# A change to a kernel

A Trainium2 kernel in raw Bass. Each change is traced through the code before it is run; then its result is given, and at the end why.

## The inputs

From the reference program:

~~~python
kernel_name = 'mk_adaln_d2_jaxref_r4_8c1d48'
~~~

The reference program's inputs, by name, type and shape:

~~~text
L0_attn_x: float32 [8, 512, 256]
L0_attn_wq: float32 [256, 256]
L0_attn_wk: float32 [256, 256]
L0_attn_wv: float32 [256, 256]
L0_attn_wproj: float32 [256, 256]
L0_attn_g_rms: float32 [16]
L0_ffn_w1_w: float32 [1024, 256]
L0_ffn_w1_s: float32 [1024]
L0_ffn_w2_w: float32 [1024, 256]
L0_ffn_w2_s: float32 [1024]
L0_ffn_h1_w: float32 [1024, 1024]
L0_ffn_h1_s: float32 [1024]
L0_ffn_h2_w: float32 [1024, 1024]
L0_ffn_h2_s: float32 [1024]
L0_ffn_w3_w: float32 [256, 1024]
L0_ffn_w3_s: float32 [256]
L0_c: float32 [8, 256]
L0_wmod: float32 [256, 1536]
L1_attn_Wq: float32 [16, 256, 16]
L1_attn_bq: float32 [16, 16]
L1_attn_Wk: float32 [16, 256, 16]
L1_attn_bk: float32 [16, 16]
L1_attn_Wv: float32 [16, 256, 16]
L1_attn_bv: float32 [16, 16]
L1_attn_Wo: float32 [16, 16, 256]
L1_attn_bo: float32 [16, 256]
L1_attn_gate: float32 [16]
L1_ffn_ln_g: float32 [256]
L1_ffn_ln_b: float32 [256]
L1_ffn_attn_w: float32 [256, 256]
L1_ffn_attn_b: float32 [256]
L1_ffn_gate_w: float32 [256, 8]
L1_ffn_w1: float32 [8, 256, 1024]
L1_ffn_b1: float32 [8, 1024]
L1_ffn_w2: float32 [8, 1024, 256]
L1_ffn_b2: float32 [8, 256]
L1_ffn_next_w: float32 [256, 256]
L1_ffn_next_b: float32 [256]
L1_c: float32 [8, 256]
L1_wmod: float32 [256, 1536]
~~~

## The kernel

This version passes the check below. Parts that the changes do not touch are left out, as marked.

~~~python
import math
from contextlib import ExitStack
import concourse.bass as bass
import numpy as np
from concourse import mybir
F32 = mybir.dt.float32
F16 = mybir.dt.float16
ACT = mybir.ActivationFunctionType
ALU = mybir.AluOpType
AX = mybir.AxisListType.X
B, T, C, H, HD = 8, 512, 256, 16, 16
TT = T // 128
FT = C // 128
HG = 4
NG = H // HG
EPS = 1e-5
WS = 64.0
# ... lines 18 to 43 left out
        self.first = static and b == 0
# ... lines 45 to 77 left out
    def sem(name):
        taken.append(nc.alloc_semaphore(name=prefix + name))
        return taken[-1]
    ctx.callback(cleared)
    return sem
def attention(nc, layer, d, keep):
# ... lines 84 to 87 left out
    with ExitStack() as ctx:
        pre = f"A{layer}_"
        sb = lambda n, s, t=F32: ctx.enter_context(nc.sbuf_tensor(pre + n, s, t))
        pb = lambda n, s, t=F32: ctx.enter_context(nc.psum_tensor(pre + n, s, t))
        sem = phase_semaphores(nc, ctx, pre)
# ... lines 93 to 97 left out
        mv = sb("mv", [128, TT, 2])
        fence = sb("fence", [128, 1])
        ve = sb("ve", [128, TT])
        lnr = sb("lnr", [128, 3, TT])
        rstd = sb("rstd", [128, TT])
        xn = sb("xn", [128, TT, C])
# ... lines 104 to 125 left out
        KT = [sb(f"KT{k}", [128, H // 2, T], F16) for k in range(2)]
        QaT = [sb(f"QaT{k}", [128, H // 2, T], F16) for k in range(2)]
        QT = [sb(f"QT{k}", [128, 2, T], F16) for k in range(2)]
        V = [sb(f"V{k}", [128, TT, H, 32]) for k in range(2)]
# ... lines 130 to 135 left out
        yT = None if L0 else sb("yT", [128, FT, T])
        ysq = None if L0 else sb("ysq", [128, C])
        ST = pb("ST", [128, 2, 2, T])
        SM = pb("SM", [128, 2, T])
        AV = pb("AV", [128, T])
        X = pb("X", [128, T])
# ... lines 142 to 149 left out
        bns, agg, ve_s, ln_s, guess, newton, xn_s = (sem(n) for n in ("bns", "agg", "ve", "ln", "guess", "newton", "xn"))
# ... lines 151 to 507 left out
        def _(pe):
# ... lines 509 to 515 left out
            def body(k):
                b = k.b
                n = b + 1
                def job(name):
# ... lines 520 to 562 left out
                    elif kind[0] == "Y":
                        g0 = int(kind[1])
                        pe.wait_ge(y_copied, ((b - 1) if g0 == 3 else b) * NG + (g0 + 1))
                        for tt in range(TT):
                            ins = nc.tensor.transpose(X[:, tt * 128:tt * 128 + 128],
                                                      ysb[:, tt * 128:tt * 128 + 128], id32[:, :])
                    elif kind[0] == "P":
                        f = int(kind[1])
                        f_ = slice(f * 128, f * 128 + 128)
                        ins = product(X[:, :], [(wp_h[:, c, f_], wp_l[:, c, f_], yTh[:, c, :], yTl[:, c, :])
                                                for c in range(FT)])
                    ins.then_inc(job_done, 1)
                def values(gg, half, par, count):
# ... lines 576 to 578 left out
                    for st in range(2):
                        for j in range(HG):
                            ins = nc.tensor.matmul(AV[32 * j:32 * j + 32, :], V[par][:, 2 * half + st, gg * HG + j, :],
# ... lines 582 to 584 left out
                def scores(g, u):
# ... lines 586 to 590 left out
                    for a in range(2):
                        r = slice(BLK * a, BLK * a + QROWS)
                        ins = nc.tensor.matmul(ST[:, u % 2, a, :], KT[k.par][r, 2 * g + pair, o:o + 128],
# ... lines 594 to 628 left out
def setup(nc, d, keep):
    with ExitStack() as ctx:
        sb = lambda n, s, t=F32: ctx.enter_context(nc.sbuf_tensor("S_" + n, s, t))
        sem = phase_semaphores(nc, ctx, "S_")
# ... lines 633 to 637 left out
        MP = ctx.enter_context(nc.psum_tensor("S_MP", [128, 2, 12, B], F32))
        wm_ld, c_ld = [sem("wm0"), sem("wm1")], sem("c_ld")
        ones_s, ident, silu, mm, moved, gated = (sem(n) for n in ("ones", "ident", "silu", "mm", "moved", "gated"))
# ... lines 641 to 660 left out
        def _(pe):
            pe.wait_ge(silu, 1)
            for l in range(2):
                pe.wait_ge(wm_ld[l], 16)
                for m in range(12):
                    for k in range(FT):
                        ins = nc.tensor.matmul(MP[:, l, m, :], wm[:, l, k, m * 128:m * 128 + 128], cs[:, l, k, :],
# ... lines 668 to 700 left out
HM = HID // 128
HS = 64.0
BLOCKS = 3 * HM + FT
def mlp0(nc, d, keep):
    table = mlp_slots()
    with ExitStack() as ctx:
        sb = lambda n, s, t=F32: ctx.enter_context(nc.sbuf_tensor("B_" + n, s, t))
        pb = lambda n, s, t=F32: ctx.enter_context(nc.psum_tensor("B_" + n, s, t))
        sem = phase_semaphores(nc, ctx, "B_")
        xT = [sb(f"xT{k}", [128, FT, T]) for k in range(2)]
        xo = sb("xo", [128, FT, T])
        xtok, xn, otok = sb("xtok", [128, TT, C]), sb("xn", [128, TT, C]), sb("otok", [128, TT, C])
        cur, gcur = sb("cur", [128, 12]), sb("gcur", [128, 12])
        gs = sb("gs", [128, FT])
        st6, mv, fence = sb("st6", [128, TT, 6]), sb("mv", [128, TT, 2]), sb("fence", [128, 1])
        ve, lnr, rstd = sb("ve", [128, TT]), sb("lnr", [128, 3, TT]), sb("rstd", [128, TT])
# ... lines 717 to 728 left out
        af = sb("af", [128, 3, T])
        uf = sb("uf", [128, 2, T])
        Hh = [sb(f"Hh{k}", [128, HM, T], F16) for k in range(2)]
        Hl = [sb(f"Hl{k}", [128, HM, T], F16) for k in range(2)]
        PA, PD, X = pb("PA", [128, 4, T]), pb("PD", [128, 2, T]), pb("X", [128, T])
# ... lines 734 to 736 left out
        x_ld = [sem(f"x_ld{k}") for k in range(2)]
        ot_st = sem("ot_st")
        row_mm, row_s, row_st = sem("row_mm"), sem("row"), sem("row_st")
        bns, agg, ve_s, ln_s, guess, newton, xn_s = (sem(n) for n in ("bns", "agg", "ve", "ln", "guess", "newton", "xn"))
# ... lines 741 to 743 left out
        high, split = sem("high"), sem("split")
# ... lines 745 to 788 left out
        def _(act):
# ... lines 790 to 792 left out
            def body(k):
                b = k.b
                for s in range(BLOCKS):
# ... lines 796 to 821 left out
                    if k.att and s < NA:
# ... lines 823 to 828 left out
                        which, m = (0, s) if s < HM else (2, s - HM) if s < 2 * HM else (3, s - 2 * HM)
                        nc.scalar.activation(af[:, s % 3, :], PA[:, s % 4, :], ACT.Silu if s < HM else ACT.Gelu,
                                             scale=sv[:, which, m:m + 1]).then_inc(a_out, 1)
# ... lines 832 to 916 left out
        def _(pe):
# ... lines 918 to 927 left out
            def gemm(out, name, cols, m, kts, xh, xl, lows, start, stop):
                for kt in kts:
                    ops = [(w(name, cols, kt, m), xh(kt)), (w(name, cols, kt, m), xl(kt))]
                    if lows:
                        ops.append((w(name, cols, kt, m, True), xh(kt)))
                    for n_, (a, c) in enumerate(ops):
                        ins = nc.tensor.matmul(out, a, c, start=start and kt == 0 and n_ == 0,
                                               stop=stop and kt == kts[-1] and n_ == len(ops) - 1)
                return ins
            def one_pass(k, lows):
                b = k.b
                n = b + 1
                def job(name):
# ... lines 941 to 943 left out
                    if name[:2] == "TB":
                        pe.wait_ge(xn_s, (n + 1) * TT)
                        for tt in range(TT):
                            ins = nc.tensor.transpose(X[:, tt * 128:tt * 128 + 128], xn[:, tt, i * 128:i * 128 + 128],
                                                      id32[:, :])
                    else:
# ... lines 950 to 954 left out
                        for a in range(2):
                            for f in range(FT):
                                o = (a * FT + f) * 128
                                tt = 2 * i + a
                                ins = nc.tensor.transpose(X[:, o:o + 128], src[:, f, tt * 128:tt * 128 + 128],
                                                          id32[:, :])
                    ins.then_inc(job_done, 1)
                for s in range(BLOCKS + 1):
                    if k.att and s < HM:
# ... lines 964 to 967 left out
                        xh, xl = (lambda kt: hh[k.par][:, kt, :]), (lambda kt: hl[k.par][:, kt, :])
# ... lines 969 to 972 left out
                    elif k.att:
# ... lines 974 to 994 left out
                        if nxt_first:
                            finish(k, of, s, lows)
                    if s in k.slot:
                        job(k.slot[s])
            def finish(k, of, s_, lows):
                out, name, cols, m, lay, done = of(s_)
                if m == 0:
                    pe.wait_ge(split, NA * k.b + (HM * lay + HM))
                src = lay % 2
                gemm(out, name, cols, m, range(HM - 2, HM), lambda kt: Hh[src][:, kt, :],
                     lambda kt: Hl[src][:, kt, :], lows, False, True).then_inc(done, 1)
# ... lines 1006 to 1013 left out
            run_batches(pe, table, body)
E8 = 8
# ... lines 1016 to 1023 stand in the diff
        sb = lambda n, s, t=F32: ctx.enter_context(nc.sbuf_tensor("D_" + n, s, t))
        pb = lambda n, s, t=F32: ctx.enter_context(nc.psum_tensor("D_" + n, s, t))
        sem = phase_semaphores(nc, ctx, "D_")
        nsum, rinv = sb("nsum", [128, H]), sb("rinv", [128, H])
# ... lines 1028 to 1040 stand in the diff
        eh = [sb(f"eh{k}", [128, 2, FT * HID], F16) for k in range(2)]
        el = [sb(f"el{k}", [128, 2, FT * HID], F16) for k in range(2)]
        yT = [sb(f"yT{k}", [128, FT, 2, EH]) for k in range(2)]
# ... lines 1044 to 1060 stand in the diff
        PA, PW, X = pb("PA", [128, 4, T]), pb("PW", [128, 2, T]), pb("X", [128, 2, T])
# ... lines 1062 to 1077 stand in the diff
        w2_mm, y2_s, y2_out, y2_low = sem("w2_mm"), sem("y2_s"), sem("y2_out"), sem("y2_low")
        n_mm, of_s, og_s, x4_s, o_st = sem("n_mm"), sem("of"), sem("og"), sem("x4"), sem("o_st")
        block = ctx.enter_context(nc.Block())
# ... lines 1081 to 1086 left out
        def _(sp):
# ... lines 1088 to 1091 left out
            def load_x(e):
                if e >= 2:
                    sp.wait_ge(y_low, FT * (e - 1))
                q0, q1, t_ = halves(e)
                for f in range(FT):
                    for a, q in enumerate((q0, q1)):
                        sp.dma_start(yT[e % 2][:, f, a, :], d["y"][q, f * 128:f * 128 + 128, t_]).then_inc(y_ld[e % 2], 16)
                if e >= 2:
                    sp.wait_ge(x3_s, 2 * (e - 1))
                for a, q in enumerate((q0, q1)):
                    sp.dma_start(x2t[e % 2][:, 2 * a:2 * a + 2, :], d["x2_tok"][q, t_, :].rearrange("(t p) c -> p t c", p=128)
                                 ).then_inc(x_ld[e % 2], 16)
            def load_rows(j):
                if j >= 3:
                    sp.wait_ge(x4_s, 2 * (2 * (j - 3) + 2))
                for a, q in enumerate((j, j + 4)):
                    sp.dma_start(rows[j % 3][:, a, :, :].rearrange("p a c -> p (a c)"),
                                 d["modrow"][q, 4:12, :].rearrange("a p -> (a p)").partition_broadcast(128)
                                 ).then_inc(r_ld[j % 3], 16)
            sp.dma_start(hsel[:, :, :], d["head_of"]).then_inc(c_ld[0], 16)
            sp.dma_start(gates[:, :], d["gate"].partition_broadcast(128)).then_inc(c_ld[1], 16)
            sp.dma_start(bo[:, :], d["bo"]).then_inc(c_ld[2], 16)
# ... lines 1114 to 1127 stand in the diff
                n = b + 2
                if n < E8:
                    if n >= 2:
# ... lines 1131 to 1134 left out
                if m is not None:
                    q0, q1, t_ = halves(m)
                    for q_, q in enumerate((q0, q1)):
                        sp.wait_ge(x4_s, 2 * m + q_ + 1)
                        sp.dma_start(d["out"][q, t_, :].rearrange("(t p) c -> p t c", p=128),
                                     xo[:, 2 * q_:2 * q_ + 2, :]).then_inc(o_st, 16)
                if n < E8:
                    load_w(n, 1)
            bodies(body)
            sp.wait_ge(o_st, 32 * E8)
        @block.gpsimd
# ... lines 1146 to 1175 stand in the diff
                    for f in range(FT):
                        pool.wait_ge(g_high, FT * a + f + 1)
# ... lines 1178 to 1199 stand in the diff
        @block.scalar
# ... lines 1201 to 1207 stand in the diff
            act.wait_ge(bT_mm, 1)
            for f in range(FT):
                nc.scalar.activation(wsm[:, 0, f, :], wsm[:, 0, f, :], ACT.Copy, scale=gsc[:, f:f + 1]).then_inc(cw_sc, 1)
                nc.scalar.activation(wsm[:, 1, f, :], wsm[:, 1, f, :], ACT.Copy, scale=vec[:, 0, f:f + 1]).then_inc(cw_sc, 1)
# ... lines 1212 to 1217 stand in the diff
                    act.wait_ge(y_sc, FT * e + f + 1)
                    nc.scalar.activation(yh[:, f, :], yT[e % 2][:, f, :, :].rearrange("p a t -> p (a t)"), ACT.Copy
                                         ).then_inc(y_high, 1)
            def weights(e, half):
                act.wait_ge(w_ld[half], 16 * (e + 1))
                if e >= 2:
                    if half == 0:
                        act.wait_ge(a_mm, NA * (e - 1))
                    else:
                        act.wait_ge(w2_mm, FT * (e - 1))
                for c in range(2):
                    o = c * HID
                    nc.scalar.activation(eh[e % 2][:, half, o:o + HID], w_st[:, half, o:o + HID], ACT.Copy, scale=WS
                                         ).then_inc(e_high, 1)
            def gelus(a, ss):
# ... lines 1233 to 1248 stand in the diff
                    for f in range(FT):
                        act.wait_ge(gf_s, FT * a + f + 1)
                        nc.scalar.activation(gh[:, f, :], gf[:, f, :], ACT.Copy).then_inc(g_high, 1)
                if e is not None:
                    weights(e, 0)
                if m is not None:
                    for f in range(FT):
                        act.wait_ge(w2_mm, FT * m + f + 1)
                        if m >= 1:
                            act.wait_ge(y2_low, FT * (m - 1) + f + 1)
                            act.wait_ge(n_mm, 2 * m)
                        sc = 1 / (WS * HS)
                        bias = eb[:, m, HM + f:HM + f + 1]
                        nc.scalar.activation(y2f[:, f, :], PW[:, f, :], ACT.Identity, bias=bias, scale=sc).then_inc(y2_s, 1)
                        nc.scalar.activation(y2h[:, f, :], PW[:, f, :], ACT.Identity, bias=bias, scale=sc).then_inc(y2_out, 1)
                if a is not None:
                    gelus(a, (0, 1))
                if m is not None:
                    for q in range(2):
                        act.wait_ge(n_mm, 2 * m + q + 1)
                        if m >= 1:
                            act.wait_ge(o_st, 32 * m)
# ... lines 1271 to 1277 stand in the diff
                        if e >= 1:
                            act.wait_ge(gf_s, FT * (e - 1) + f + 1)
# ... lines 1280 to 1296 stand in the diff
        @block.vector
        def _(dve):
            dve.wait_ge(c_ld[1], 16)
            nc.vector.tensor_scalar(gates[:, :], gates[:, :], 0.0, 1.0, ALU.max, ALU.min).then_inc(ninv, 1)
            dve.wait_ge(c_ld[3], 16)
# ... lines 1302 to 1308 stand in the diff
                nc.vector.tensor_tensor(selw[:, 1, f, :], hsel[:, f, :], gates[:, :], ALU.mult).then_inc(gsel, 1)
            dve.wait_ge(gsel, 2)
            nc.vector.tensor_reduce(gsc[:, :], selw[:, 1, :, :], AX, ALU.add).then_inc(gsel, 1)
            dve.wait_ge(root, 1)
            nc.vector.tensor_reduce(nsum[:, :].rearrange("p (g j) -> p g j", j=HG),
                                    keep["norm2"][:, :, :].rearrange("p (b g) (t j) -> p g j b t", g=NG, j=HG),
                                    mybir.AxisListType.XY, ALU.add).then_inc(nred, 1)
            dve.wait_ge(ntot, 1)
            nc.vector.tensor_scalar(rinv[:, :], X[:, 0, 0:H], 1.0 / (B * T), 1e-5, ALU.mult, ALU.max).then_inc(ninv, 1)
            dve.wait_ge(ninv, 4)
            nc.vector.reciprocal(rinv[:, :], rinv[:, :]).then_inc(ninv, 1)
            dve.wait_ge(ninv, 5)
            for f in range(FT):
# ... lines 1322 to 1335 stand in the diff
                                           in1=wsh[:, :, :, :].rearrange("p a k n -> p (a k n)"),
                                           op0=ALU.mult, op1=ALU.subtract).then_inc(cw_low, 1)
            def weights(e, half):
                for c in range(2):
                    o = c * HID
                    dve.wait_ge(e_high, 4 * e + 2 * half + c + 1)
                    nc.vector.scalar_tensor_tensor(out=el[e % 2][:, half, o:o + HID], in0=w_st[:, half, o:o + HID],
                                                   scalar=WS, in1=eh[e % 2][:, half, o:o + HID],
                                                   op0=ALU.mult, op1=ALU.subtract).then_inc(e_low, 1)
            def statistics(src, nth, ready):
                for tt in range(TT):
                    ready(tt)
                    nc.vector.bn_stats(st6[:, tt, :], src[:, tt, :]).then_inc(bns, 1)
                dve.wait_ge(bns, TT * (nth + 1))
                nc.vector.memset(fence[:, :], 0.0)
# ... lines 1351 to 1383 stand in the diff
                        j = e // 2
# ... lines 1385 to 1397 stand in the diff
                    for tt in range(TT):
                        nc.vector.scalar_tensor_tensor(out=ht[:, tt, :], in0=x3[e % 3][:, tt, :], scalar=mv[:, tt, 0:1],
                                                       in1=R[:, tt // 2, CB, :], op0=ALU.subtract, op1=ALU.mult
                                                       ).then_inc(u_s, 1)
                    for tt in range(TT):
                        dve.wait_ge(u_s, TT * e + tt + 1)
                        nc.vector.scalar_tensor_tensor(out=ht[:, tt, :], in0=ht[:, tt, :], scalar=rstd[:, tt:tt + 1],
                                                       in1=R[:, tt // 2, SB, :], op0=ALU.mult, op1=ALU.add).then_inc(h_s, 1)
                if a is not None:
                    splits(a, (0, 1))
                if e is not None:
                    statistics(ht, 2 * e + 1, lambda tt: dve.wait_ge(h_s, TT * e + tt + 1))
                    if e >= 1:
                        dve.wait_ge(td_mm, FT * e)
                    for tt in range(TT):
# ... lines 1413 to 1440 stand in the diff
                for kt in range(FT):
# ... lines 1442 to 1467 stand in the diff
                    if s == 0:
                        pe.wait_ge(g_low, FT * (a + 1))
                        pe.wait_ge(e_low, 4 * a + 2)
                    t = NA * a + s
                    if t >= 4:
                        pe.wait_ge(a_out, t - 3)
                    w = lambda t_: lambda kt: t_[a % 2][:, 0, kt * HID + s * 128:kt * HID + s * 128 + 128]
                    product(PA[:, s % 4, :], w(eh), w(el), lambda kt: gh[:, kt, :], lambda kt: gl[:, kt, :]).then_inc(a_mm, 1)
            def second(m, c):
                if c == 0:
                    pe.wait_ge(e_low, 4 * m + 4)
                    if m >= 1:
                        pe.wait_ge(of_s, 2 * m)
                pe.wait_ge(split, NA * m + 2 * c + 2)
                for f in range(FT):
                    w = lambda t_: lambda kt: t_[m % 2][:, 1, kt * C + f * 128:kt * C + f * 128 + 128]
                    ins = product(PW[:, f, :], w(eh), w(el), lambda kt: Hh[:, kt, :], lambda kt: Hl[:, kt, :],
                                  range(2 * c, 2 * c + 2), c == 0, c == 3)
                    if c == 3:
                        ins.then_inc(w2_mm, 1)
# ... lines 1488 to 1494 stand in the diff
                    pe.wait_ge(gf_s, FT * (e - 1) + q + 1)
# ... lines 1496 to 1504 stand in the diff
                    pe.wait_ge(free, 2 * e + f + 1)
                    for tt in range(TT):
                        ins = nc.tensor.transpose(X[:, f, tt * 128:tt * 128 + 128], src[:, tt, f * 128:f * 128 + 128], id32[:, :])
                    ins.then_inc(done, 1)
            def gate(e):
                for f in range(FT):
                    pe.wait_ge(h2_low, FT * (e + 1))
                    w = lambda t_: lambda kt: t_[:, 1, kt, f * 128:f * 128 + 128]
                    product(X[:, f, :], w(wsh), w(wsl), lambda kt: h2h[:, kt, :], lambda kt: h2l[:, kt, :]).then_inc(g_mm, 1)
            def body(b, e, a, m):
# ... lines 1515 to 1538 stand in the diff
        sb = lambda n, s, t=F32: ctx.enter_context(nc.sbuf_tensor(n, s, t))
        keep = {"id32": sb("id32", [128, 128]), "id16": sb("id16", [128, 128], F16),
                "mod": sb("mod", [128, 2, B, 12]),
                "norm2": sb("norm2", [128, B * NG, H])}
# ... lines 1543 to 1551 left out
def kernel(**inputs):
# ... lines 1553 to 1559 left out
    def rows(w):
# ... lines 1561 to 1604 left out
~~~

## The check

Each version is built for the chip and then run in the instruction-level simulator with its race detector on. The run must end, and the outputs must be finite and agree with the reference within bounds. A version can fail by a data race, a semaphore race, a deadlock, NaN or inf, wrong values, a read of memory that it has not written, or a refusal by the build. The simulator fills memory that was never written with NaN and refuses most reads of bytes that still belong to an earlier tile.

## Change 1, to the kernel above

~~~diff
--- before.py
+++ after.py
@@ -1016,8 +1016,6 @@
 EH = T // 2
 NROWS = 4
 GA, SB, CB, GB = range(NROWS)
-I32 = mybir.dt.int32
-STEPS = 12
 def experts(nc, d, keep):
     NA = HM
     with ExitStack() as ctx:
@@ -1028,13 +1026,12 @@
         hsel, gates, selw = sb("hsel", [128, FT, H]), sb("gates", [128, H]), sb("selw", [128, 2, FT, H])
         rsc, gsc = sb("rsc", [128, FT]), sb("gsc", [128, FT])
         ones = sb("ones", [128, 128])
-        bo, gcol, gcolB = sb("bo", [H, C]), sb("gcol", [H, 1]), sb("gcolB", [H, 128])
-        bobr = sb("bobr", [128, C])
+        bo, gcol = sb("bo", [H, C]), sb("gcol", [H, 1])
         wsm = sb("wsm", [128, 3, FT, C])
         wsh, wsl = sb("wsh", [128, 3, FT, C], F16), sb("wsl", [128, 3, FT, C], F16)
         vec = sb("vec", [128, 3, FT])
         bT = sb("bT", [128, FT])
-        nbf, nbl, nb2 = sb("nbf", [1, C]), sb("nbl", [1, C], F16), sb("nb2", [2, C], F16)
+        rowf, rowl, row2 = sb("rowf", [1, 2, C]), sb("rowl", [1, 2, C], F16), sb("row2", [2, 2, C], F16)
         ones2 = sb("ones2", [2, 128], F16)
         eb = sb("eb", [128, E8, HM + FT])
         w_st = sb("w_st", [128, 2, FT * HID])
@@ -1044,17 +1041,17 @@
         yh, yl = sb("yh", [128, FT, T], F16), sb("yl", [128, FT, T], F16)
         x2t = [sb(f"x2t{k}", [128, TT, C]) for k in range(2)]
         rows = [sb(f"rows{k}", [128, 2, NROWS, C]) for k in range(3)]
-        gab = [sb(f"gab{k}", [128, 2, C]) for k in range(2)]
         x3 = [sb(f"x3{k}", [128, TT, C]) for k in range(3)]
         st6, mv, fence = sb("st6", [128, TT, 6]), sb("mv", [128, TT, 2]), sb("fence", [128, 1])
-        ve, ri, rt = sb("ve", [128, TT]), sb("ri", [128, TT], I32), sb("rt", [128, TT])
+        ve, r0, rt = sb("ve", [128, TT]), sb("r0", [128, TT]), sb("rt", [128, TT])
+        power = sb("power", [128, TT])
         rstd = sb("rstd", [128, TT])
         ht, xn = sb("ht", [128, TT, C]), sb("xn", [128, TT, C])
         hTb = sb("hTb", [128, FT, T])
         h2h, h2l = sb("h2h", [128, FT, T], F16), sb("h2l", [128, FT, T], F16)
         gf = sb("gf", [128, FT, T])
         gh, gl = sb("gh", [128, FT, T], F16), sb("gl", [128, FT, T], F16)
-        af = sb("af", [128, 2, T])
+        af = sb("af", [128, 4, T])
         Hh, Hl = sb("Hh", [128, HM, T], F16), sb("Hl", [128, HM, T], F16)
         y2f, y2h, y2l = sb("y2f", [128, FT, T]), sb("y2h", [128, FT, T], F16), sb("y2l", [128, FT, T], F16)
         xo = sb("xo", [128, TT, C])
@@ -1062,16 +1059,15 @@
         c_ld = [sem(f"c_ld{k}") for k in range(8)]
         root, nred, ntot, ninv, nsel, gsel = (sem(n) for n in ("root", "nred", "ntot", "ninv", "nsel", "gsel"))
         gcol_s, bsum, bob_s, bT_mm, bT_s = (sem(n) for n in ("gcol", "bsum", "bob_s", "bT_mm", "bT"))
-        nb_high, nb_low, nb_ld = sem("nb_high"), sem("nb_low"), sem("nb_ld")
+        row_high, row_low, row_ld = sem("row_high"), sem("row_low"), sem("row_ld")
         cw_sc, cw_high, cw_low, ones_s = sem("cw_sc"), sem("cw_high"), sem("cw_low"), sem("ones_s")
         w_ld = [sem(f"w_ld{k}") for k in range(2)]
         y_ld = [sem(f"y_ld{k}") for k in range(2)]
         x_ld = [sem(f"x_ld{k}") for k in range(2)]
         r_ld = [sem(f"r_ld{k}") for k in range(3)]
         e_high, e_low = sem("e_high"), sem("e_low")
-        y_sc, y_high, y_low, gab_s, x2g_s, z_mm, z_sc, x3_s = (sem(n) for n in ("y_sc", "y_high", "y_low", "gab", "x2g",
-                                                                               "z_mm", "z_sc", "x3"))
-        bns, agg, newton, u_s, h_s, xn_s = (sem(n) for n in ("bns", "agg", "newton", "u", "h", "xn"))
+        y_sc, y_high, y_low, z_mm, z_sc, x3_s = (sem(n) for n in ("y_sc", "y_high", "y_low", "z_mm", "z_sc", "x3"))
+        bns, agg, ve_s, guess, newton, u_s, h_s, xn_s = (sem(n) for n in ("bns", "agg", "ve", "guess", "newton", "u", "h", "xn"))
         th_mm, th_out, td_mm, h2_high, h2_low = (sem(n) for n in ("th_mm", "th_out", "td_mm", "h2_high", "h2_low"))
         g_mm, gf_s, g_high, g_low = (sem(n) for n in ("g_mm", "gf", "g_high", "g_low"))
         a_mm, a_out, high, split = sem("a_mm"), sem("a_out"), sem("high"), sem("split")
@@ -1114,14 +1110,14 @@
             sp.dma_start(gcol[:, :], d["gate"].unsqueeze(1)).then_inc(c_ld[3], 16)
             sp.dma_start(wsm[:, :, :, :], d["w_small"].rearrange("a (k p) n -> p a k n", p=128)).then_inc(c_ld[4], 16)
             sp.dma_start(vec[:, :, :], d["vec"].rearrange("a p f -> p a f")).then_inc(c_ld[5], 16)
-            sp.dma_start(nbf[:, :], d["next_b"].unsqueeze(0)).then_inc(c_ld[7], 16)
+            sp.dma_start(rowf[:, 1, :], d["next_b"].unsqueeze(0)).then_inc(c_ld[7], 16)
             load_x(0)
             load_rows(0)
             load_w(0, 0)
             load_w(0, 1)
             sp.dma_start(eb[:, :, :], d["eb"].rearrange("e p f -> p e f")).then_inc(c_ld[6], 16)
-            sp.wait_ge(nb_low, 1)
-            sp.dma_start(nb2[1:2, :], nbl[:, :]).then_inc(nb_ld, 16)
+            sp.wait_ge(row_low, 1)
+            sp.dma_start(row2[1:2, :, :], rowl[:, :, :]).then_inc(row_ld, 16)
             load_x(1)
             load_rows(1)
             def body(b, e, a, m):
@@ -1146,30 +1142,26 @@
         def _(pool):
             nc.gpsimd.memset(ones[:, :], 1.0).then_inc(ones_s, 1)
             nc.gpsimd.memset(ones2[:, :], 1.0).then_inc(ones_s, 1)
+            nc.gpsimd.memset(power[:, :], -0.5).then_inc(ones_s, 1)
+            pool.wait_ge(ones_s, 3)
             def prepare(e):
-                if e == 0:
-                    pool.wait_ge(nsel, 3)
-                pool.wait_ge(y_ld[e % 2], 64 * (e // 2 + 1))
-                for f in range(FT):
-                    v = yT[e % 2][:, f, :, :]
-                    nc.gpsimd.tensor_scalar(v, v, rsc[:, f:f + 1], None, ALU.mult).then_inc(y_sc, 1)
-                j = e // 2
-                if e % 2 == 0:
-                    pool.wait_ge(r_ld[j % 3], 32 * (j // 3 + 1))
-                    if e == 0:
-                        pool.wait_ge(bob_s, 1)
-                    nc.gpsimd.tensor_tensor(gab[j % 2][:, :, :], rows[j % 3][:, :, GA, :],
-                                            bobr[:, :].unsqueeze(1).to_broadcast([128, 2, C]), ALU.mult).then_inc(gab_s, 1)
-                pool.wait_ge(x_ld[e % 2], 32 * (e // 2 + 1))
-                pool.wait_ge(gab_s, j + 1)
-                for q in range(2):
-                    v = x2t[e % 2][:, 2 * q:2 * q + 2, :]
-                    nc.gpsimd.tensor_tensor(v, v, gab[j % 2][:, q, :].unsqueeze(1).to_broadcast([128, 2, C]), ALU.add
-                                            ).then_inc(x2g_s, 1)
                 for f in range(FT):
                     pool.wait_ge(y_high, FT * e + f + 1)
                     nc.gpsimd.tensor_tensor(yl[:, f, :], yT[e % 2][:, f, :, :].rearrange("p a t -> p (a t)"), yh[:, f, :],
                                             ALU.subtract).then_inc(y_low, 1)
+            def finish(m):
+                for q in range(2):
+                    v = xo[:, 2 * q:2 * q + 2, :]
+                    pool.wait_ge(of_s, 2 * m + q + 1)
+                    nc.gpsimd.tensor_tensor(v, v, rows[(m // 2) % 3][:, q, GB, :].unsqueeze(1).to_broadcast([128, 2, C]),
+                                            ALU.mult).then_inc(og_s, 1)
+                    pool.wait_ge(og_s, 2 * m + q + 1)
+                    nc.gpsimd.tensor_tensor(v, v, x3[m % 3][:, 2 * q:2 * q + 2, :], ALU.add).then_inc(x4_s, 1)
+            def root_of(nth):
+                pool.wait_ge(ve_s, nth + 1)
+                if nth >= 1:
+                    pool.wait_ge(newton, 3 * nth)
+                nc.gpsimd.tensor_tensor(r0[:, :], ve[:, :], power[:, :], ALU.pow).then_inc(guess, 1)
             prepare(0)
             def body(b, e, a, m):
                 if a is not None:
@@ -1178,22 +1170,20 @@
                         nc.gpsimd.tensor_tensor(gl[:, f, :], gf[:, f, :], gh[:, f, :], ALU.subtract).then_inc(g_low, 1)
                 if e is not None:
                     for q in range(2):
-                        pool.wait_ge(x2g_s, 2 * e + q + 1)
+                        if q == 0:
+                            pool.wait_ge(x_ld[e % 2], 32 * (e // 2 + 1))
                         pool.wait_ge(z_sc, 2 * e + q + 1)
                         v = x3[e % 3][:, 2 * q:2 * q + 2, :]
                         nc.gpsimd.tensor_tensor(v, v, x2t[e % 2][:, 2 * q:2 * q + 2, :], ALU.add).then_inc(x3_s, 1)
+                    root_of(2 * e)
                 if m is not None:
                     for f in range(FT):
                         pool.wait_ge(y2_out, FT * m + f + 1)
                         nc.gpsimd.tensor_tensor(y2l[:, f, :], y2f[:, f, :], y2h[:, f, :], ALU.subtract).then_inc(y2_low, 1)
+                if e is not None:
+                    root_of(2 * e + 1)
                 if m is not None:
-                    for q in range(2):
-                        v = xo[:, 2 * q:2 * q + 2, :]
-                        pool.wait_ge(of_s, 2 * m + q + 1)
-                        nc.gpsimd.tensor_tensor(v, v, rows[(m // 2) % 3][:, q, GB, :].unsqueeze(1).to_broadcast([128, 2, C]),
-                                                ALU.mult).then_inc(og_s, 1)
-                        pool.wait_ge(og_s, 2 * m + q + 1)
-                        nc.gpsimd.tensor_tensor(v, v, x3[m % 3][:, 2 * q:2 * q + 2, :], ALU.add).then_inc(x4_s, 1)
+                    finish(m)
                 if b + 2 < E8:
                     prepare(b + 2)
             bodies(body)
@@ -1201,7 +1191,8 @@
         def _(act):
             nc.scalar.activation(keep["norm2"][:, :, :], keep["norm2"][:, :, :], ACT.Sqrt).then_inc(root, 1)
             act.wait_ge(c_ld[7], 16)
-            nc.scalar.activation(nb2[0:1, :], nbf[:, :], ACT.Copy, scale=WS).then_inc(nb_high, 1)
+            act.wait_ge(bob_s, 1)
+            nc.scalar.activation(row2[0:1, :, :], rowf[:, :, :], ACT.Copy, scale=WS).then_inc(row_high, 1)
             act.wait_ge(c_ld[4], 16)
             act.wait_ge(c_ld[5], 16)
             act.wait_ge(gsel, 3)
@@ -1212,6 +1203,12 @@
             act.wait_ge(cw_sc, 2 * FT)
             nc.scalar.activation(wsh[:, :, :, :], wsm[:, :, :, :], ACT.Copy, scale=WS).then_inc(cw_high, 1)
             def prepare(e):
+                if e == 0:
+                    act.wait_ge(nsel, 3)
+                act.wait_ge(y_ld[e % 2], 64 * (e // 2 + 1))
+                for f in range(FT):
+                    v = yT[e % 2][:, f, :, :]
+                    nc.scalar.activation(v, v, ACT.Copy, scale=rsc[:, f:f + 1]).then_inc(y_sc, 1)
                 if e >= 1:
                     act.wait_ge(z_mm, 2 * e)
                 for f in range(FT):
@@ -1233,16 +1230,16 @@
                 for s in ss:
                     t = NA * a + s
                     act.wait_ge(a_mm, t + 1)
-                    if t >= 2:
-                        act.wait_ge(split, t - 1)
+                    if t >= 4:
+                        act.wait_ge(split, t - 3)
                     if a == 0 and s == 0:
                         act.wait_ge(c_ld[6], 16)
-                    nc.scalar.activation(af[:, s % 2, :], PA[:, s % 4, :], ACT.Gelu, bias=eb[:, a, s:s + 1], scale=1 / WS
+                    nc.scalar.activation(af[:, s % 4, :], PA[:, s % 4, :], ACT.Gelu, bias=eb[:, a, s:s + 1], scale=1 / WS
                                          ).then_inc(a_out, 1)
                     if a >= 1 and s == 0:
                         act.wait_ge(w2_mm, FT * a)
                     act.wait_ge(a_out, t + 1)
-                    nc.scalar.activation(Hh[:, s, :], af[:, s % 2, :], ACT.Copy, scale=HS).then_inc(high, 1)
+                    nc.scalar.activation(Hh[:, s, :], af[:, s % 4, :], ACT.Copy, scale=HS).then_inc(high, 1)
             prepare(0)
             def body(b, e, a, m):
                 if a is not None:
@@ -1271,7 +1268,7 @@
                         nc.scalar.activation(xo[:, 2 * q:2 * q + 2, :].rearrange("p t c -> p (t c)"), PW[:, q, :], ACT.Gelu,
                                              scale=1 / WS).then_inc(of_s, 1)
                 if a is not None:
-                    gelus(a, (2, 3))
+                    gelus(a, (2, 3, 4))
                 if e is not None:
                     for f in range(FT):
                         act.wait_ge(th_mm, FT * e + f + 1)
@@ -1280,17 +1277,15 @@
                         if e == 0:
                             act.wait_ge(bT_s, 1)
                         nc.scalar.activation(hTb[:, f, :], X[:, f, :], ACT.Identity, bias=bT[:, f:f + 1]).then_inc(th_out, 1)
+                    weights(e, 1)
                 if a is not None:
-                    gelus(a, (4, 5))
+                    gelus(a, (5, 6, 7))
                 if e is not None:
-                    weights(e, 1)
                     for f in range(FT):
                         act.wait_ge(td_mm, FT * e + f + 1)
                         if e >= 1:
                             act.wait_ge(g_mm, FT * e)
                         nc.scalar.activation(h2h[:, f, :], X[:, f, :], ACT.Copy).then_inc(h2_high, 1)
-                if a is not None:
-                    gelus(a, (6, 7))
                 if b + 2 < E8:
                     prepare(b + 2)
             bodies(body)
@@ -1302,7 +1297,9 @@
             nc.vector.tensor_scalar(gcol[:, :], gcol[:, :], 0.0, 1.0, ALU.max, ALU.min).then_inc(ninv, 1)
             dve.wait_ge(ninv, 2)
             nc.vector.tensor_scalar(gates[:, :], gates[:, :], 1.0 / H, None, ALU.mult).then_inc(ninv, 1)
-            nc.vector.tensor_scalar(gcolB[:, :], gcol[:, :].to_broadcast([H, 128]), 1.0 / H, None, ALU.mult).then_inc(gcol_s, 1)
+            nc.vector.tensor_scalar(gcol[:, :], gcol[:, :], 1.0 / H, None, ALU.mult).then_inc(gcol_s, 1)
+            dve.wait_ge(bsum, 1)
+            nc.vector.tensor_copy(rowf[:, 0, :], X[0:1, 1, 0:C]).then_inc(bob_s, 1)
             dve.wait_ge(ninv, 3)
             dve.wait_ge(c_ld[0], 16)
             for f in range(FT):
@@ -1322,14 +1319,12 @@
                 nc.vector.tensor_tensor(selw[:, 0, f, :], hsel[:, f, :], rinv[:, :], ALU.mult).then_inc(nsel, 1)
             dve.wait_ge(nsel, 2)
             nc.vector.tensor_reduce(rsc[:, :], selw[:, 0, :, :], AX, ALU.add).then_inc(nsel, 1)
-            dve.wait_ge(bsum, 1)
-            nc.vector.tensor_copy(bobr[:, :], X[:, 1, 0:C]).then_inc(bob_s, 1)
             dve.wait_ge(c_ld[5], 16)
             dve.wait_ge(bT_mm, 1)
             nc.vector.tensor_tensor(bT[:, :], X[:, 1, C:C + FT], vec[:, 2, :], ALU.add).then_inc(bT_s, 1)
-            dve.wait_ge(nb_high, 1)
-            nc.vector.scalar_tensor_tensor(out=nbl[:, :], in0=nbf[:, :], scalar=WS, in1=nb2[0:1, :],
-                                           op0=ALU.mult, op1=ALU.subtract).then_inc(nb_low, 1)
+            dve.wait_ge(row_high, 1)
+            nc.vector.scalar_tensor_tensor(out=rowl[:, :, :], in0=rowf[:, :, :], scalar=WS, in1=row2[0:1, :, :],
+                                           op0=ALU.mult, op1=ALU.subtract).then_inc(row_low, 1)
             dve.wait_ge(cw_high, 1)
             nc.vector.scalar_tensor_tensor(out=wsl[:, :, :, :].rearrange("p a k n -> p (a k n)"),
                                            in0=wsm[:, :, :, :].rearrange("p a k n -> p (a k n)"), scalar=WS,
@@ -1351,33 +1346,32 @@
                 for tt in range(TT):
                     nc.vector.bn_aggr(mv[:, tt, :], st6[:, tt, :]).then_inc(agg, 1)
                 dve.wait_ge(agg, TT * (nth + 1))
-                k = STEPS * nth
-                nc.vector.tensor_scalar(ve[:, :], mv[:, :, 1], EPS, None, ALU.add).then_inc(newton, 1)
-                dve.wait_ge(newton, k + 1)
-                nc.vector.tensor_scalar(ri[:, :], ve[:, :].bitcast(I32), 1, None, ALU.logical_shift_right).then_inc(newton, 1)
-                dve.wait_ge(newton, k + 2)
-                nc.vector.tensor_scalar(ri[:, :], ri[:, :], -1.0, float(0x5F3759DF), ALU.mult, ALU.add).then_inc(newton, 1)
-                y = ri[:, :].bitcast(F32)
-                for i in range(3):
-                    dve.wait_ge(newton, k + 3 * i + 3)
-                    nc.vector.tensor_tensor(rt[:, :], y, y, ALU.mult).then_inc(newton, 1)
-                    dve.wait_ge(newton, k + 3 * i + 4)
-                    nc.vector.scalar_tensor_tensor(out=rt[:, :], in0=rt[:, :], scalar=-0.5, in1=ve[:, :],
-                                                   op0=ALU.mult, op1=ALU.mult).then_inc(newton, 1)
-                    dve.wait_ge(newton, k + 3 * i + 5)
-                    nc.vector.scalar_tensor_tensor(out=rstd[:, :], in0=rt[:, :], scalar=1.5, in1=y,
-                                                   op0=ALU.add, op1=ALU.mult).then_inc(newton, 1)
-                    y = rstd[:, :]
-                dve.wait_ge(newton, k + STEPS)
+                nc.vector.tensor_scalar(ve[:, :], mv[:, :, 1], EPS, None, ALU.add).then_inc(ve_s, 1)
+                dve.wait_ge(guess, nth + 1)
+                nc.vector.tensor_tensor(rt[:, :], r0[:, :], r0[:, :], ALU.mult).then_inc(newton, 1)
+                dve.wait_ge(newton, 3 * nth + 1)
+                nc.vector.scalar_tensor_tensor(out=rt[:, :], in0=rt[:, :], scalar=-0.5, in1=ve[:, :],
+                                               op0=ALU.mult, op1=ALU.mult).then_inc(newton, 1)
+                dve.wait_ge(newton, 3 * nth + 2)
+                nc.vector.scalar_tensor_tensor(out=rstd[:, :], in0=rt[:, :], scalar=1.5, in1=r0[:, :],
+                                               op0=ALU.add, op1=ALU.mult).then_inc(newton, 1)
+                dve.wait_ge(newton, 3 * nth + 3)
             def splits(a, ss):
                 for s in ss:
                     t = NA * a + s
                     dve.wait_ge(high, t + 1)
                     if a >= 1 and s == 0:
                         dve.wait_ge(w2_mm, FT * a)
-                    nc.vector.scalar_tensor_tensor(out=Hl[:, s, :], in0=af[:, s % 2, :], scalar=HS, in1=Hh[:, s, :],
+                    nc.vector.scalar_tensor_tensor(out=Hl[:, s, :], in0=af[:, s % 4, :], scalar=HS, in1=Hh[:, s, :],
                                                    op0=ALU.mult, op1=ALU.subtract).then_inc(split, 1)
             def body(b, e, a, m):
+                if a is not None:
+                    for f in range(FT):
+                        dve.wait_ge(g_mm, FT * a + f + 1)
+                        if a >= 1:
+                            dve.wait_ge(g_low, FT * a)
+                        nc.vector.scalar_tensor_tensor(out=gf[:, f, :], in0=X[:, f, :], scalar=1 / WS, in1=hTb[:, f, :],
+                                                       op0=ALU.mult, op1=ALU.add).then_inc(gf_s, 1)
                 if e is not None:
                     R = rows[(e // 2) % 3]
                     if e % 2 == 0:
@@ -1385,13 +1379,13 @@
                         dve.wait_ge(r_ld[j % 3], 32 * (j // 3 + 1))
                     if e >= 3:
                         dve.wait_ge(x4_s, 2 * (e - 2))
+                    weights(e, 0)
                     for q in range(2):
                         dve.wait_ge(z_mm, 2 * e + q + 1)
                         nc.vector.scalar_tensor_tensor(
                             out=x3[e % 3][:, 2 * q:2 * q + 2, :], in0=X[:, q, :].rearrange("p (t c) -> p t c", t=2),
                             scalar=1 / WS, in1=R[:, q, GA, :].unsqueeze(1).to_broadcast([128, 2, C]),
                             op0=ALU.mult, op1=ALU.mult).then_inc(z_sc, 1)
-                    weights(e, 0)
                     statistics(x3[e % 3], 2 * e, lambda tt: dve.wait_ge(x3_s, 2 * e + tt // 2 + 1))
                     if e >= 1:
                         dve.wait_ge(th_mm, FT * e)
@@ -1413,28 +1407,24 @@
                         nc.vector.tensor_scalar(xn[:, tt, :], ht[:, tt, :], mv[:, tt, 0:1], rstd[:, tt:tt + 1],
                                                 ALU.subtract, ALU.mult).then_inc(xn_s, 1)
                 if a is not None:
-                    splits(a, (2, 3, 4, 5))
+                    splits(a, (2, 3, 4))
                 if e is not None:
                     weights(e, 1)
+                if a is not None:
+                    splits(a, (5, 6))
+                if e is not None:
                     for f in range(FT):
                         dve.wait_ge(h2_high, FT * e + f + 1)
                         nc.vector.tensor_tensor(h2l[:, f, :], X[:, f, :], h2h[:, f, :], ALU.subtract).then_inc(h2_low, 1)
                 if a is not None:
-                    splits(a, (6, 7))
-                if e is not None:
-                    for f in range(FT):
-                        dve.wait_ge(g_mm, FT * e + f + 1)
-                        if e >= 1:
-                            dve.wait_ge(g_low, FT * e)
-                        nc.vector.scalar_tensor_tensor(out=gf[:, f, :], in0=X[:, f, :], scalar=1 / WS, in1=hTb[:, f, :],
-                                                       op0=ALU.mult, op1=ALU.add).then_inc(gf_s, 1)
+                    splits(a, (7,))
             bodies(body)
         @block.tensor
         def _(pe):
             id32 = keep["id32"]
             pe.wait_ge(gcol_s, 1)
             pe.wait_ge(c_ld[2], 16)
-            nc.tensor.matmul(X[:, 1, 0:C], gcolB[:, :], bo[:, :], start=True, stop=True).then_inc(bsum, 1)
+            nc.tensor.matmul(X[0:1, 1, 0:C], gcol[:, :], bo[:, :], start=True, stop=True).then_inc(bsum, 1)
             pe.wait_ge(c_ld[4], 16)
             pe.wait_ge(c_ld[5], 16)
             for f in range(FT):
@@ -1442,26 +1432,25 @@
                     ins = nc.tensor.matmul(X[:, 1, C + f:C + f + 1], wsm[:, 1, kt, f * 128:f * 128 + 128], vec[:, 1, kt:kt + 1],
                                            start=kt == 0, stop=kt == FT - 1)
             ins.then_inc(bT_mm, 1)
-            pe.wait_ge(ones_s, 2)
+            pe.wait_ge(ones_s, 3)
             pe.wait_ge(nred, 1)
             nc.tensor.matmul(X[:, 0, 0:H], ones[:, :], nsum[:, :], start=True, stop=True).then_inc(ntot, 1)
             pe.wait_ge(cw_low, 1)
-            pe.wait_ge(nb_ld, 16)
+            pe.wait_ge(row_ld, 16)
             def product(out, wh_, wl_, xh, xl, kts=range(FT), start=True, stop=True):
                 ops = [(a(kt), c(kt)) for kt in kts for a, c in ((wh_, xh), (wh_, xl), (wl_, xh))]
                 for n_, (a, c) in enumerate(ops):
                     ins = nc.tensor.matmul(out, a, c, start=start and n_ == 0, stop=stop and n_ == len(ops) - 1)
                 return ins
-            def token_rows(out, xh, xl, which, q, bias):
+            def token_rows(out, xh, xl, which, q, row):
                 for t in range(2):
                     o = out[:, t * C:t * C + C]
                     t_ = slice((2 * q + t) * 128, (2 * q + t) * 128 + 128)
-                    if bias:
-                        nc.tensor.matmul(o, ones2[:, :], nb2[:, :], start=True, stop=False)
+                    nc.tensor.matmul(o, ones2[:, :], row2[:, row, :], start=True, stop=False)
                     ops = [(a[:, kt, t_], c[:, which, kt, :]) for kt in range(FT)
                            for a, c in ((xh, wsh), (xl, wsh), (xh, wsl))]
                     for n_, (a, c) in enumerate(ops):
-                        ins = nc.tensor.matmul(o, a, c, start=n_ == 0 and not bias, stop=n_ == len(ops) - 1)
+                        ins = nc.tensor.matmul(o, a, c, start=False, stop=n_ == len(ops) - 1)
                 return ins
             def first(a, ss):
                 for s in ss:
@@ -1488,7 +1477,7 @@
             def last(m):
                 for q in range(2):
                     pe.wait_ge(y2_low, FT * (m + 1))
-                    token_rows(PW[:, q, :], y2h, y2l, 2, q, True).then_inc(n_mm, 1)
+                    token_rows(PW[:, q, :], y2h, y2l, 2, q, 1).then_inc(n_mm, 1)
             def project(e, q):
                 pe.wait_ge(y_low, FT * (e + 1))
                 if e >= 1:
@@ -1496,9 +1485,8 @@
                 elif q == 0:
                     pe.wait_ge(ninv, 4)
                 else:
-                    pe.wait_ge(bob_s, 1)
                     pe.wait_ge(bT_s, 1)
-                token_rows(X[:, q, :], yh, yl, 0, q, False).then_inc(z_mm, 1)
+                token_rows(X[:, q, :], yh, yl, 0, q, 0).then_inc(z_mm, 1)
             def turn(e, src, ready, free, done):
                 for f in range(FT):
                     pe.wait_ge(ready, TT * (e + 1))
@@ -1515,24 +1503,22 @@
                 for c in range(4):
                     if m is not None:
                         second(m, c)
-                    if e is not None and c in (0, 1):
-                        project(e, c)
+                    if a is not None and c == 0:
+                        gate(a)
+                    if e is not None and c in (1, 2):
+                        project(e, c - 1)
                 if a is not None:
                     first(a, (0, 1))
                 if m is not None:
                     last(m)
                 if a is not None:
-                    first(a, (2, 3))
+                    first(a, (2, 3, 4))
                 if e is not None:
                     turn(e, ht, h_s, z_sc, th_mm)
                 if a is not None:
-                    first(a, (4, 5))
+                    first(a, (5, 6, 7))
                 if e is not None:
                     turn(e, xn, xn_s, th_out, td_mm)
-                if a is not None:
-                    first(a, (6, 7))
-                if e is not None:
-                    gate(e)
             bodies(body)
 def program(nc, d):
     with ExitStack() as ctx:
~~~

### Trace

1. Hunks in order.
- Declarations: `I32`, `STEPS`, `gcolB`, `bobr`, `gab`, `ri` go. `rowf`, `rowl`, `row2`, `r0`, `power` come in, and `af` grows from 2 to 4 slots.
- Semaphores: the `nb_*` names become `row_*`, `gab_s` and `x2g_s` go, and `ve_s` and `guess` come in.
- SP: `next_b` goes to `rowf[:, 1, :]`, and `rowl` is copied to `row2[1:2]`.
- Pool: the scaling and `gab` work leaves, and `finish` and `root_of` (a `pow`) come in.
- ACT: `row2[0:1]` waits for `bob_s`, the `yT` scaling arrives, and the gelus regroup as (0,1), (2,3,4), (5,6,7).
- DVE: `gcol` is scaled in place, the read of bank X1 moves early, one Newton step replaces three, and `gf` moves to the next body.
- PE: a one-row `bsum` matmul, biased `token_rows`, `gate(a)` at c == 0, and no `bob_s` wait in `project`.

2. Space, per partition. `af` adds 4096 bytes. `rowf`, `rowl` and `row2` add 1024 + 512 + 512, and `power` adds 16. `gcolB`, `bobr` and `gab` return 512 + 1024 + 4096. The net growth is 528 bytes, which is small.

3. Pipeline indices. `prepare(0)` comes before the bodies and `prepare(b + 2)` sits inside them, which fits e = b+1, a = b, m = b-1 from b = -1. The lines of `bodies` are left out.

4. Does moving `gate` break the X banks? Order for e = 0: `project` writes X[q] and `z_sc` reads it. `turn(ht)` waits for `z_sc`, and `turn(xn)` waits for `th_out`. `h2_high` and `h2_low` follow. In the next body `gate(0)` waits for `h2_low` 2, and DVE forms `gf` on `g_mm` 1 and 2. `project(1, q)` waits for `gf_s` q+1. Middle trip e = 4: `project` wants `gf_s` 7 and 8, given by a = 3 at the head of that DVE body. Last: a = 7 has `gate` with e None. Each bank passes from reader to writer by a wait.

5. Does the new order deadlock? Body 1 has e = 2, a = 1, m = 0.
- PE `gate(1)` needs `h2_low` 4 from body 0. DVE `gf`, ACT `gh` and Pool `gl` follow, then ACT and DVE `weights(2, 0)`.
- `project` gives `z_mm` 5 and 6. Pool adds, then `root_of(4)` wants `ve_s` 5, which DVE gives after `x3_s` 6.
- Pool `y2l` needs `y2_out` 1 and 2, which follow `second(0, 3)`. `root_of(5)` then needs DVE past `splits(1, (0, 1))`, which need `first(1, (0, 1))`, the gelus and `w2_mm` 2.
- `last(0)` needs `y2_low` 2, given before `root_of(5)`. `finish(0)` comes after.
- gelu s = 4 (t = 12) wants `split` 9, and s = 7 (t = 15) wants 12. DVE does (0,1), then (2,3,4), before it needs `e_high` 11 and 12 for `weights(2, 1)`. ACT does those before s = 5.
- PE s = 7 wants `a_out` 12, and ACT has reached 13 after its (2,3,4) group.
No cycle appears.

6. `af` slots: the gelu at t waits for `split` t-3, so the split of t-4 has read slot s % 4. `Hl` reads the same slot. This closes.

7. Removed Pool waits. `r_ld` was waited on by Pool for `gab`. DVE still waits for it at even e, before `z_sc`, and Pool waits for `z_sc` before later reading row GB, so the load is ordered. `x_ld` moved to q == 0 and covers both halves. `load_x` overwrites `x2t` only after `x3_s`. The bias WS·bob divided by WS and multiplied by GA equals the old `gab`, so the values agree.

8. The `yT` scaling on ACT waits for `nsel` 3 and `y_ld`, then `y_sc` before `yh`. Pool's subtraction waits for `y_high`, and the reload waits for `y_low`. `y_sc` now has one incrementing engine.

9. `root_of`: the r0 overwrite waits for `newton` 3·nth, and DVE rewrites `ve` only after `guess`. At nth = 15 Pool waits for `newton` 45, and DVE counts to 48. `power` is covered by `ones_s` 3. Operands are SBUF fp32; the Trainium skill does not say whether Pool accepts `pow`.

10. Row data. `rowf[:, 1]` is waited on by `c_ld[7]` and `rowf[:, 0]` by `bob_s`, both on ACT before `row2[0:1]`. DVE waits for `row_high`, SP for `row_low`, PE for `row_ld`. No unwritten byte is read. The `gcol` chain is also covered: `ninv` 2, then `gcol_s`.

11. Is the early read of X1 ordered against PE? DVE now runs `dve.wait_ge(bsum, 1)` and `tensor_copy(rowf[:, 0, :], X[0:1, 1, 0:C])` straight after `gcol_s`. PE after `bsum` waits only for `c_ld[4]` and `c_ld[5]`, which are input DMAs. It then writes `X[:, 1, C + f:C + f + 1]` for f = 0 and 1.
X[:, 1] is 512 fp32, which is 2048 bytes: one bank. The copy reads columns 0 to 255 on partition 0, and the matmuls write columns 256 and 257 on all quadrants, quadrant 0 among them. The bytes are disjoint, but bank and quadrant are shared.

12. Was this ordered before? The old copy stood after DVE's `dve.wait_ge(ntot, 1)`. PE increments `ntot` after the `bT` matmuls, and the Trainium skill (PSUM page) says matmuls complete in program order. The old copy therefore followed them. Now it precedes `ntot`. No PE wait before the `bT` matmuls names `bob_s`, and `project`'s `bob_s` wait is deleted. `bT_mm` is waited on by DVE only later.

13. Does that count as a conflict? The PSUM page of the Trainium skill says two engines on one bank and quadrant collide whatever the columns, with an error and mostly wrong data for the reader. It asks for guarding by bank and quadrant. Nothing guards this pair: `c_ld[4]` and `c_ld[5]` can land before or after the copy.

14. Neighbours of that pair: `bT` reads X1 after `bT_mm`, and `project(0, 1)` waits for `bT_s`, which is after the copy on DVE. Bank 0 is guarded by `ninv` 4. Only the step 11 pair is open.

15. Weighing: waits, values and space close on the printed lines. The open fault is the start-up read of bank X1 by DVE beside PE's `bT` matmuls. It is an absent order on every schedule, although an actual overlap depends on DMA timing. A race on a PSUM bank is forecast. The doubt is whether the detector judges by bank or only by overlapping bytes.

Verdict before the run: it fails with a data race (chance of passing: 24 in 100).

### Result

The version failed with a data race.

~~~text
PsumBankConflict: PSUM bank conflict (core 0): PE WRITE(D_X) and the earlier DVE READ(D_X) both use PSUM bank 7, partitions 0-31, and nothing orders them: the earlier instruction is DVE instruction #2580 and engine PE is only synchronized with DVE instructions through #2579.
Prior Instruction I-18324 : DVE TensorCopy wait:S[D_bsum]>=1 out=[dt.float32@D_rowf_set:[[512, 1], [1, 256]]] in=[dt.float32@D_X_set+512:[[1024, 1], [1, 256]]]  update:S[D_bob_s]++1
Current Instruction I-19184 :  PE Matmult wait:S[D_c_ld5]>=16 out=[dt.float32@D_X_set+768:[[1024, 128], [1, 1]]] in=[dt.float32@D_vec_set+2:[[6, 128], [1, 1]], dt.float32@D_wsm_set+512:[[1536, 128], [1, 128]]] start_tensor_calc=True stop_tensor_calc=False tile_size=(128, 128) tile_position=(0, 0) 
~~~

## Trying a fix

Steps 11 to 13 found it: DVE instruction #2580, I-18324, reads `D_X` on `D_bsum`, and PE's I-19184 is the first `bT` matmul, synchronized only through #2579. PE needs `bob_s` before its next write to bank X1.

~~~diff
--- before.py
+++ after.py
@@ -1426,4 +1426,5 @@
             pe.wait_ge(c_ld[2], 16)
             nc.tensor.matmul(X[0:1, 1, 0:C], gcol[:, :], bo[:, :], start=True, stop=True).then_inc(bsum, 1)
+            pe.wait_ge(bob_s, 1)
             pe.wait_ge(c_ld[4], 16)
             pe.wait_ge(c_ld[5], 16)
~~~

The copy's own increment now precedes both `bT` matmuls. It needs only `bsum`, issued before the wait, so no cycle forms. Later uses of X1 pass through `bT_mm` and `bT_s`, and bank X0 through `ninv` 4. No count or space changes. The remaining risk is a fault that the early stop hid, such as in `pow` on Pool or in the regrouped bodies, whose printed waits close. Chance of passing: 85 in 100.

The patched version passed the check.

The pass confirms that `pe.wait_ge(bob_s, 1)` orders the reported pair and that no other fault stops the check; it was not run on a chip. The patch cures the fault and gives up only the overlap of the copy with the `bT` matmuls. The same wait could stand after `c_ld[5]`. The forecast's "both `bT` matmuls" is wrong: two columns times two `kt` values make four.

## Why change 1 failed

The deciding rule, cited in step 13 and applied in the message, goes by bank and quadrant, not by address. Before the change, the `ntot` wait ahead of the copy to `bobr` ordered it after the `bT` matmuls. A chip could be harmed: the PSUM page reports a collision error and mostly wrong data for the reader when the accesses overlap. Whether they overlap depends on DMA timing.

The trace in hindsight. Steps 11 to 13 decided it. Recounted and holding: 528 bytes net in step 2, `gf_s` 7 and 8 in step 4, `split` 9 and 12, `e_high` 11 and 12 and `a_out` 12 in step 5, `newton` 45 and 48 in step 9. The result settles step 15's doubt: the check judges by bank and partitions, not by overlapping bytes. The patched version keeps the `pow` line, so its pass shows that the build and simulator accept it, closing step 9's open point there. Step 3 rested on the left-out lines of `bodies`.

To carry over. When a PSUM read or write is moved earlier on its engine, list which waits it used to follow, and check every access by another engine to the same bank and quadrant that those waits ordered, even at disjoint columns.
